# A change to a kernel

A Trainium2 kernel in Tile. Each change is traced through the code before it is run; then its result is given, and at the end why.

## The inputs

From the reference program:

~~~python
kernel_name = 'mk_adj_resnorm_d4_adj_512_889e3e'
~~~

The reference program's inputs, by name, type and shape:

~~~text
x: float32 [128, 128, 512]
adj: float32 [128, 128]
L0_gnn_weight: float32 [512, 512]
L0_gnn_bias: float32 [512]
L1_gnn_Wq: float32 [512, 512]
L1_gnn_Wk: float32 [512, 512]
L1_gnn_Wv: float32 [512, 512]
L2_gnn_W: float32 [512, 512]
L2_gnn_a: float32 [1024, 1]
L2_gnn_beta: float32 [1]
L3_gnn_b: float32 [128]
~~~

## The kernel

This version passes the check below.

~~~python
from contextlib import ExitStack
import concourse.bass as bass
import concourse.tile as tile
from concourse import mybir
from concourse.masks import make_identity
from concourse._compat import with_exitstack
FP = mybir.dt.float32
AF = mybir.ActivationFunctionType
ALU = mybir.AluOpType
AX = mybir.AxisListType
EPS = 1e-5
ALPHA = 0.2
class InOrder:
    def __init__(self, tc, engine):
        self.tc, self.engine = tc, engine
    def __getattr__(self, name):
        op = getattr(self.engine, name)
        return lambda *args, **kw: self.tc.keep_in_program_order(op(*args, **kw))
@with_exitstack
def kernel_body(
    ctx: ExitStack,
    tc: tile.TileContext,
    x: bass.AP,
    adj: bass.AP,
    w0: bass.AP,
    bias0: bass.AP,
    wq: bass.AP,
    wk: bass.AP,
    wv: bass.AP,
    w2: bass.AP,
    a2: bass.AP,
    beta: bass.AP,
    b3: bass.AP,
    out: bass.AP,
):
    nc = tc.nc
    pe, dve, act, pool = (InOrder(tc, e) for e in (nc.tensor, nc.vector, nc.scalar, nc.gpsimd))
    sync = InOrder(tc, nc.sync)
    B, N, D = x.shape
    P = 128
    assert N == P and D % P == 0
    K = D // P
    Q = P // 32
    H = D // 2
    G = 4
    NG = B // G
    WARM = 8
    assert B % G == 0 and K == 4
    const = ctx.enter_context(tc.tile_pool(name="const", bufs=1))
    data = ctx.enter_context(tc.tile_pool(name="data", bufs=2))
    work = ctx.enter_context(tc.tile_pool(name="work", bufs=1))
    small = ctx.enter_context(tc.tile_pool(name="small", bufs=4))
    psum = ctx.enter_context(tc.tile_pool(name="psum", bufs=1, space=bass.MemoryType.PSUM))
    dram = ctx.enter_context(tc.tile_pool(name="dram", bufs=2, space=bass.MemoryType.DRAM))
    def bank(name):
        return psum.tile([P, D], FP, tag="ps", name=name, bufs=3)
    def on_all(row, n):
        return bass.AP(tensor=row.tensor, offset=row.offset, ap=[[0, P], [1, n]])
    adj_sb = const.tile([P, P], FP)
    nc.sync.dma_start(adj_sb, adj)
    x1, x2, x3 = {}, {}, {}
    def load(g):
        x1[g] = data.tile([P, G, D], FP, tag="x1", name=f"x1_{g}", bufs=3)
        if g == 0:
            for b in range(G):
                nc.sync.dma_start(x1[g][:, b, :], x[b])
                if b == 1:
                    nc.sync.dma_start(bias_sb, on_all(bias0, D))
        else:
            sync.dma_start(x1[g], x[g * G : (g + 1) * G].rearrange("b n d -> n b d"))
    bias_sb = const.tile([P, D], FP)
    load(0)
    w0_sb = const.tile([P, K, D], FP)
    nc.scalar.dma_start(w0_sb, w0.rearrange("(k p) f -> p k f", p=P))
    wq_sb = work.tile([P, K, D], FP, tag="tv", name="wq_sb")
    nc.sync.dma_start(wq_sb, wq.rearrange("(k p) f -> p k f", p=P))
    wk_sb = work.tile([P, K, D], FP, tag="c", name="wk_sb")
    nc.sync.dma_start(wk_sb, wk.rearrange("(k p) f -> p k f", p=P))
    wv_sb = work.tile([P, K, D], FP, tag="xB", name="wv_sb")
    nc.sync.dma_start(wv_sb, wv.rearrange("(k p) f -> p k f", p=P))
    w2_sb = const.tile([P, K, D], FP)
    nc.sync.dma_start(w2_sb, w2.rearrange("(k p) f -> p k f", p=P))
    a_sb = data.tile([P, 2, D], FP, tag="x3", name="a_sb")
    nc.sync.dma_start(a_sb.rearrange("p s d -> p (s d)"), on_all(a2, 2 * D))
    beta_sb = const.tile([P, 1], FP)
    nc.sync.dma_start(beta_sb, on_all(beta, 1))
    b3_sb = const.tile([P, 1], FP)
    nc.sync.dma_start(b3_sb, b3.rearrange("(p o) -> p o", o=1))
    bias_halves = {0: bias_sb[:, :H], 2: bias_sb[:, H:]}
    ident = const.tile([P, P], FP)
    make_identity(nc, ident)
    for tag, n in (("r0", 2), ("r12", 1)):
        for i in range(n):
            r = psum.tile([P, 2, H], FP, tag=tag, name=f"first_{tag}_{i}", bufs=n)
            pe.matmul(r, ident, ident[:, None, :].to_broadcast([P, G, P]), start=True, stop=True)
    mhalf = const.tile([P, G], FP)
    dve.memset(mhalf, -0.5)
    adjT = const.tile([P, P], FP)
    pt = bank("p_adjT")
    pe.transpose(pt[:, :P], adj_sb, ident)
    dve.tensor_copy(adjT, pt[:, :P])
    warm = bank("p_warm")
    for i in range(WARM):
        pe.matmul(warm[:, :P], ident, ident, start=True, stop=True)
    adj_b = adj_sb[:, None, :].to_broadcast([P, G, P])
    adjT_b = adjT[:, None, :].to_broadcast([P, G, P])
    m_qk = const.tile([P, K, D], FP)
    wvT = const.tile([P, K, D], FP)
    wa = psum.tile([P, 2, D], FP, tag="wa", name="wa")
    wa_sum = const.tile([P, 2], FP)
    beta_i = const.tile([P, P], FP)
    beta_b = beta_i[:, None, :].to_broadcast([P, G, P])
    def weight_blocks(at, key, w, keep=0, tag=None):
        def blk(kh, ch):
            return w[:, 2 * kh : 2 * kh + 2, H * ch : H * ch + H]
        t = {}
        def factor(i):
            if i == 0:
                home, args = (const, {}) if tag is None else (data, dict(tag=tag))
                u = home.tile([P, 3 + keep, 2, H], FP, name=f"t_{key}", **args)
                t.update({2: u[:, 0], 3: u[:, 1], 4: u[:, 2]})
                t[1] = u[:, 3] if keep else blk(0, 1)
                bw[key] = {
                    1: blk(0, 0), 2: blk(1, 0), 3: blk(1, 1), 4: t[4], 5: t[1], 6: t[2], 7: t[3],
                }
            to, left, op, right = (
                (3, blk(1, 1), ALU.subtract, blk(0, 1)),
                (2, t[3], ALU.add, blk(0, 0)),
                (4, blk(1, 0), ALU.subtract, t[2]),
                (1, blk(0, 1), ALU.subtract, blk(0, 0)),
            )[i]
            dve.tensor_tensor(t[to], left, right, op)
        for i in range(4):
            emit(at[i], factor, i)
    bw = {}
    def prepare_v(c):
        pv = bank(f"p_wv{c}")
        for e in range(K):
            pe.transpose(pv[:, e * P : (e + 1) * P], wv_sb[:, e, c * P : (c + 1) * P], ident)
        act.copy(wvT[:, c, :], pv)
    col = const.tile([P, 2, K], FP)
    def prepare_dots(k):
        for i in range(2):
            scr = work.tile([P, D], FP, tag="scr", name=f"scr_wa_{i}_{k}", bufs=2)
            dve.scalar_tensor_tensor(
                scr,
                w2_sb[:, k, :],
                1.0,
                a_sb[:, i, :],
                op0=ALU.mult,
                op1=ALU.mult,
                accum_out=col[:, i, k : k + 1],
            )
    def prepare_rows():
        for i in range(2):
            for k in range(K):
                pe.transpose(
                    wa[:, i, k * P : (k + 1) * P],
                    col[:, i, k : k + 1].to_broadcast([P, P]),
                    ident,
                )
    pieces = []
    def emit(at, f, *args):
        pieces.append((at, lambda: f(*args)))
    def each(at, f):
        for b in range(len(at)):
            emit(at[b], f, b)
    def row(at, step, n=G):
        return [at + i * step for i in range(n)]
    TABLE = dict(
        load=[-20], y=row(0.5, 1), y_sums=row(4.3, 0.5), y_w=row(7, 1, 7),
        stats0=row(14.4, 0.4), norm0=[16.2], apply0=row(16.8, 0.33),
        turn=row(21.4, 1), turn_blocks=row(18.4, 0.6),
        move=row(20.5, 0.1), x_sums=row(25.3, 0.5), m=row(28, 1, 7), scores=row(36.5, 1),
        masked=[39.95], squares=[40.4], turn_rel=[40.3],
        move_rel=row(41.2, 0.1), inverse=[42.5], v=row(42, 1, 7), attend=row(50.6, 1),
        residual=row(51.0, 1), dots=[51.7, 53.8, 54.9, 55.6], norm1=[54.6], scale=[57.2],
        apply1=row(65.4, 0.33),
        spread=[57.3], leaky=[62.6], weighted=[62.9], greatest=[63.9], exps=[64.0],
        divide=[65.2], turn_att=[68.6], with_beta=[69.0], turn_blocks_2=[65.7], move_2=[65.8], gather=row(71.5, 1),
        z_sums=row(75.3, 0.5), z_w=row(77, 1, 7), exp=[86.0, 87.0, 96.0, 99.6],
        elu=[86.4, 87.4, 96.8, 100.3], norm2=[101.4], apply2=row(102.4, 0.33),
        widen=[104.2, 104.9, 105.6, 106.3], top=[104.7, 105.4, 106.1, 106.8],
        norm3=[107.4], apply3=row(108.4, 0.33), store=[109.8],
    )
    FIRST = {
        0: dict(stats0=row(15.8, 0.02), norm0=[15.95], apply0=row(18.0, 0.1), turn=row(20.4, 0.3),
                dots=row(57.8, 0.1), scale=[58.9], spread=[61.6]),
        1: dict(y=row(-9.5, 0.3), y_sums=row(-4.0, 0.1), apply0=row(18.0, 0.1), turn=row(20.3, 0.3),
                x_sums=row(22.5, 0.5)),
    }
    LAST = {
        NG - 3: dict(
            exp=[0.8, 10.5, 13.0, 18.0], elu=[4.4, 12.3, 17.2, 20.9], norm2=[23.3],
            apply2=row(24.6, 0.8), squares3=row(28.0, 0.8), widen=[44.7, 54.9, 55.0, 59.3],
            top=[45.6, 58.77, 58.78, 61.05], norm3=[64.32], apply3=row(66.0, 0.8), store=[69.0],
        ),
        NG - 2: dict(
            scale=[4.2], apply1=row(4.5, 0.9), spread=[6.9], leaky=[7.4], weighted=[9.0],
            greatest=[11.5], exps=[12.2], divide=[14.6], turn_att=[18.35], with_beta=[19.6],
            gather=row(33.1, 0.9), z_sums=row(37.0, 0.05),
            z_w=[37.2, 38.9, 41.0, 42.7, 44.9, 46.6, 48.3], exp=[50.3, 51.0, 53.0, 57.0],
            elu=[51.95, 54.2, 58.8, 64.35], norm2=[66.6], apply2=row(67.9, 0.8),
            widen=[69.3, 70.2, 74.5, 77.3], top=[74.3, 74.9, 76.2, 77.7], stats3=row(75.7, 0.05),
            norm3=[75.95], apply3=row(79.0, 0.8), store=[82.0],
        ),
        NG - 1: dict(
            m=[0.0, 1.73, 3.46, 5.2, 7.4, 9.1, 10.8], scores=row(12.7, 0.9), masked=[16.4],
            squares=[17.2], turn_rel=[20.3], inverse=[19.0],
            v=[16.7, 18.4, 20.6, 22.3, 24.0, 25.8, 27.5],
            attend=row(29.4, 0.86), residual=row(30.4, 0.87), stats1=row(33.9, 0.1),
            norm1=[34.3], dots=row(34.4, 0.1), scale=[42.7], apply1=row(39.0, 0.8),
            spread=[44.0], leaky=[44.1], weighted=[45.6],
            greatest=[47.0], exps=row(48.0, 0.6), divide=row(48.7, 0.6),
            turn_att=row(49.2, 0.6), with_beta=row(49.7, 0.6), gather=[50.0, 50.9, 55.2, 59.6],
            z_w=[51.8, 56.1, 60.4, 63.9], exp=[55.3, 59.6, 63.9, 67.5],
            elu=[56.5, 62.0, 67.5, 70.9], norm2=[58.75, 64.3, 69.8, 73.2],
            apply2=[60.2, 65.8, 71.3, 74.7], widen=[67.45, 68.4, 73.4, 76.0],
            stats3=[61.1, 66.65, 74.1, 76.5], norm3=[62.0, 67.45, 74.2, 76.6],
            top=[69.86, 73.25, 75.5, 77.0],
            apply3=[70.9, 74.3, 76.4, 78.0], store=[71.8, 75.2, 77.3, 78.9],
        ),
    }
    SLOT = 2.48
    LAST_M = 28.0 * (NG - 1) + 28
    def times(g):
        t = {key: [28.0 * g + v for v in at] for key, at in TABLE.items()}
        t.update({key: [28.0 * g + v for v in at] for key, at in FIRST.get(g, {}).items()})
        t.update({key: [LAST_M + v / SLOT for v in at] for key, at in LAST.get(g, {}).items()})
        return t
    ORDER = (1, 2, 6, 5, 7, 3, 4)
    REGION = {1: 0, 6: 0, 7: 0, 4: 0, 2: 1, 5: 2, 3: 2}
    BLOCK = {1: (0, 0), 2: (0, 0), 6: (0, 1), 3: (0, 1), 5: (1, 1), 7: (1, 1), 4: (1, 0)}
    def left_factors(at, s, aT, tag, name, keep):
        def blk(nh, kh):
            return s[aT][:, 2 * kh : 2 * kh + 2, 2 * P * nh : 2 * P * (nh + 1)]
        def first():
            sums = work.tile([P, 3 + keep, 2, 2 * P], FP, tag=tag, name=f"s_{name}")
            s1, s2, s4 = (sums[:, i] for i in range(3))
            s3 = sums[:, 3] if keep else blk(1, 0)
            s["f"] = {1: blk(0, 0), 2: blk(0, 1), 3: s4, 4: blk(1, 1), 5: s1, 6: s2, 7: s3}
            pool.tensor_tensor(s1, blk(1, 0), blk(1, 1), ALU.add)
        emit(at[0], first)
        emit(at[1], lambda: pool.tensor_tensor(s["f"][6], s["f"][5], blk(0, 0), ALU.subtract))
        emit(at[2], lambda: pool.tensor_tensor(s["f"][7], blk(0, 0), blk(1, 0), ALU.subtract))
        emit(at[3], lambda: pool.tensor_tensor(s["f"][3], blk(0, 1), s["f"][6], ALU.subtract))
    def by_rows(p, a, b, first):
        for j in range(2):
            for k in range(2):
                pe.matmul(
                    p[:, j, :],
                    a[:, k, j * P : (j + 1) * P],
                    b[:, k, :],
                    start=(first and j == 0 and k == 0),
                    stop=(j == 1 and k == 1),
                    skip_group_check=True,
                )
    def by_columns(p, a, b, first):
        for c in range(2):
            for k in range(2):
                pe.matmul(
                    p[:, c, :],
                    b[:, k, c * P : (c + 1) * P],
                    a[:, k, :],
                    start=(first and c == 0 and k == 0),
                    stop=(c == 1 and k == 1),
                    skip_group_check=True,
                )
    def product(at, name, mul, s, w, c, fresh, begin=None, before=None, lead=0.7):
        r = {}
        def fill(where):
            r[where] = region(where)
            act.copy(r[where], before[where][:, None, :].to_broadcast([P, 2, H]))
        def region(where):
            return psum.tile(
                [P, 2, H],
                FP,
                tag="r0" if where == 0 else "r12",
                name=f"r{where}_{name}",
                bufs=2 if where == 0 else 1,
            )
        def step(i):
            if i == 1 and begin is not None:
                begin()
            where = REGION[i]
            first = i in (1, 2, 5)
            if first and before is not None and where in before:
                first = False
            elif first:
                r[where] = region(where)
            mul(r[where], s["f"][i], bw[w][i], first)
        def out(i):
            p, dst = r[REGION[i]], c(*BLOCK[i])
            if fresh and i in (1, 6, 5, 4):
                act.copy(dst, p)
            else:
                dve.tensor_tensor(dst, p, dst, ALU.add)
        for n, i in enumerate(ORDER):
            if before is not None and i in (1, 5):
                emit(at[n] - (0.7 if i == 5 else lead), fill, REGION[i])
            emit(at[n], step, i)
            emit(at[n] + 0.72, out, i)
    def rows_of(t):
        return lambda nh, ch: t()[:, 2 * nh : 2 * nh + 2, H * ch : H * ch + H]
    def stats(s, g, b, t):
        if b == 0:
            s["mv"] = small.tile([P, G, 2], FP, tag="mv", name=f"mv_{g}", bufs=6)
        st = small.tile([P, 6], FP, tag="st", name=f"st_{g}_{b}")
        dve.bn_stats(st, t)
        dve.bn_aggr(s["mv"][:, b, :], st)
    def norm(at, apply_at, s, g, t):
        n = G // len(at)
        def spread(i):
            sl = slice(i * n, i * n + n)
            ve = small.tile([P, n], FP, tag=f"ve{n}", name=f"ve_{g}_{i}")
            dve.tensor_scalar(ve, s["mv"][:, sl, 1], EPS, None, op0=ALU.add)
            s["r", i] = small.tile([P, n], FP, tag=f"rstd{n}", name=f"rstd_{g}_{i}")
            pool.tensor_tensor(s["r", i], ve, mhalf[:, sl], ALU.pow)
        def shift(i):
            sl = slice(i * n, i * n + n)
            s["nm", i] = small.tile([P, n], FP, tag=f"nmean{n}", name=f"nmean_{g}_{i}")
            dve.scalar_tensor_tensor(
                s["nm", i], s["mv"][:, sl, 0], -1.0, s["r", i], op0=ALU.mult, op1=ALU.mult
            )
        def apply(b):
            i, j = b // n, b % n
            act.activation(
                t()[:, b, :],
                t()[:, b, :],
                AF.Identity,
                bias=s["nm", i][:, j : j + 1],
                scale=s["r", i][:, j : j + 1],
            )
        each(at, spread)
        for i in range(len(at)):
            emit(apply_at[i * n] - 0.1, shift, i)
        each(apply_at, apply)
    def layer0(g, t):
        s = {}
        def aggregate(b):
            if b == 0:
                s["yT"] = work.tile([P, K, G * P], FP, tag="aT_yz", name=f"yT_{g}")
            p = bank(f"p_y_{g}_{b}")
            for k in range(K):
                pe.matmul(
                    p[:, k * P : (k + 1) * P],
                    x1[g][:, b, k * P : (k + 1) * P],
                    adjT,
                    start=True,
                    stop=True,
                )
            act.copy(
                s["yT"][:, :, b * P : (b + 1) * P], p.rearrange("p (k n) -> p k n", k=K)
            )
        if g > 0:
            emit(t["load"][0], load, g)
        each(t["y"], aggregate)
        left_factors(t["y_sums"], s, "yT", "s_yz", f"y_{g}", 0)
        product(
            t["y_w"],
            f"y_{g}",
            by_rows,
            s,
            "0",
            rows_of(lambda: x1[g]),
            False,
            before=bias_halves,
            lead=4.4 if g == 0 else 0.7,
        )
        each(t["stats0"], lambda b: stats(s, f"0_{g}", b, x1[g][:, b, :]))
        norm(t["norm0"], t["apply0"], s, f"0_{g}", lambda: x1[g])
    def layer1(g, t):
        s = {}
        def turn_blocks(b):
            if b == 0:
                s["xB"] = work.tile([P, Q, K, G, P // Q], FP, tag="xB", name=f"xB_{g}")
                s["xT"] = work.tile([P, K, G * P], FP, tag="aT_x", name=f"xT_{g}")
            dve.transpose(
                s["xB"][:, :, :, b, :].rearrange("p q k u -> p k q u"),
                x1[g][:, b, :].rearrange("p (k q u) -> p k q u", k=K, q=Q),
            )
        def move(a):
            n = P // Q
            for q in range(Q):
                sync.dma_start(
                    s["xT"][q * n : (q + 1) * n].rearrange("p k (b n) -> p (k b) n", b=G)[
                        :, :, a * n : (a + 1) * n
                    ],
                    s["xB"][a * n : (a + 1) * n, q].rearrange("p k b n -> p (k b) n"),
                )
        def turn(b):
            if b == 0:
                s["xT"] = work.tile([P, K, G * P], FP, tag="aT_x", name=f"xT_{g}")
            p = bank(f"p_xT_{g}_{b}")
            for k in range(K):
                pe.transpose(
                    p[:, k * P : (k + 1) * P], x1[g][:, b, k * P : (k + 1) * P], ident
                )
            act.copy(
                s["xT"][:, :, b * P : (b + 1) * P], p.rearrange("p (k n) -> p k n", k=K)
            )
        def begin_middle():
            s["tT"] = work.tile([P, K, G * P], FP, tag="tv", name=f"tT_{g}")
        def middle_block(nh, ch):
            return s["tT"][:, 2 * ch : 2 * ch + 2, 2 * P * nh : 2 * P * (nh + 1)]
        def scores(b):
            if b == 0:
                s["p"] = bank(f"p_rel_{g}")
            for k in range(K):
                pe.matmul(
                    s["p"][:, b * P : (b + 1) * P],
                    s["tT"][:, k, b * P : (b + 1) * P],
                    s["xT"][:, k, b * P : (b + 1) * P],
                    start=(k == 0),
                    stop=(k == K - 1),
                )
        def masked():
            s["rel"] = work.tile([P, G, P], FP, tag="rel", name=f"rel_{g}", bufs=2)
            dve.tensor_tensor(
                s["rel"], s["p"].rearrange("p (b n) -> p b n", b=G), adjT_b, ALU.mult
            )
        def squares():
            s["n2"] = small.tile([P, G], FP, tag="n2", name=f"n2_{g}")
            for b in range(G):
                scr = work.tile([P, P], FP, tag="sq", name=f"sq_{g}_{b}", bufs=2)
                act.activation(
                    scr, s["rel"][:, b, :], AF.Square, accum_out=s["n2"][:, b : b + 1]
                )
        def turn_rel():
            s["relB"] = work.tile([P, 2, Q, 2 * P // Q], FP, tag="relB", name=f"relB_{g}")
            s["relT"] = work.tile([P, 2, 2 * P], FP, tag="relT", name=f"relT_{g}")
            for b in range(G):
                dve.transpose(
                    s["relB"][:, b // 2].rearrange("p q (u j) -> p q u j", j=2)[:, :, :, b % 2],
                    s["rel"][:, b, :].rearrange("p (q u) -> p q u", q=Q),
                )
        def turn_last():
            p = bank(f"p_relT_{g}")
            for b in range(G):
                pe.transpose(p[:, b * P : (b + 1) * P], s["rel"][:, b, :], ident)
            s["relT"] = work.tile([P, 2, 2 * P], FP, tag="relT", name=f"relT_{g}")
            act.copy(
                s["relT"].rearrange("p h (n j) -> p h j n", j=2),
                p.rearrange("p (h j n) -> p h j n", h=2, j=2),
            )
        def move_rel(a):
            n = P // Q
            for q in range(Q):
                sync.dma_start(
                    s["relT"][q * n : (q + 1) * n, :, 2 * a * n : 2 * (a + 1) * n],
                    s["relB"][a * n : (a + 1) * n, :, q, :],
                )
        def inverse():
            s["rn"] = small.tile([P, G], FP, tag="rn", name=f"rn_{g}")
            pool.tensor_tensor(s["rn"], s["n2"], mhalf, ALU.pow)
        def begin_values():
            s["v"] = work.tile([P, G, D], FP, tag="tv", name=f"v_{g}")
        def attend(b):
            s["o", b] = bank(f"p_o1_{g}_{b}")
            pe.matmul(
                s["o", b],
                s["relT"][:, b // 2, :].rearrange("p (n j) -> p n j", j=2)[:, :, b % 2],
                s["v"][:, b, :],
                start=True,
                stop=True,
            )
        def residual(b):
            if b == 0:
                x2[g] = data.tile([P, G, D], FP, tag="x2", name=f"x2_{g}")
            dve.scalar_tensor_tensor(
                x2[g][:, b, :],
                s["o", b],
                s["rn"][:, b : b + 1],
                x1[g][:, b, :],
                op0=ALU.mult,
                op1=ALU.add,
            )
            if g < NG - 1:
                stats(s, f"1_{g}", b, x2[g][:, b, :])
        def dots(b):
            if b == 0:
                s["d"] = small.tile([P, 2, G], FP, tag="d12", name=f"d12_{g}")
            for i in range(2):
                scr = work.tile([P, D], FP, tag="scr", name=f"scr_{g}_{b}_{i}", bufs=2)
                dve.scalar_tensor_tensor(
                    scr,
                    x2[g][:, b, :],
                    1.0,
                    wa[:, i, :],
                    op0=ALU.mult,
                    op1=ALU.mult,
                    accum_out=s["d"][:, i, b : b + 1],
                )
        def scale_dots():
            for i in range(2):
                dve.scalar_tensor_tensor(
                    s["d"][:, i, :],
                    s["mv"][:, :, 0],
                    wa_sum[:, i : i + 1],
                    s["d"][:, i, :],
                    op0=ALU.mult,
                    op1=ALU.add,
                )
            dve.tensor_tensor(
                s["d"], s["d"], s["r", 0][:, None, :].to_broadcast([P, 2, G]), ALU.mult
            )
            s12[g] = s["d"]
        if g < 2:
            each(t["turn"], turn)
        else:
            each(t["turn_blocks"], turn_blocks)
            each(t["move"], move)
        left_factors(t["x_sums"], s, "xT", "s_x", f"x_{g}", 1)
        product(t["m"], f"m_{g}", by_columns, s, "m", middle_block, True, begin_middle)
        each(t["scores"], scores)
        emit(t["masked"][0], masked)
        emit(t["squares"][0], squares)
        if g < NG - 1:
            emit(t["turn_rel"][0], turn_rel)
            each(t["move_rel"], move_rel)
        else:
            emit(t["turn_rel"][0], turn_last)
        emit(t["inverse"][0], inverse)
        product(t["v"], f"v_{g}", by_rows, s, "v", rows_of(lambda: s["v"]), True, begin_values)
        each(t["attend"], attend)
        each(t["residual"], residual)
        if g == NG - 1:
            each(t["stats1"], lambda b: stats(s, f"1_{g}", b, x2[g][:, b, :]))
        each(t["dots"], dots)
        emit(t["scale"][0], scale_dots)
        norm(t["norm1"], t["apply1"], s, f"1_{g}", lambda: x2[g])
    s12 = {}
    def layer2(g, t):
        s = {}
        late = g >= NG - 2
        def spread():
            if late or g == 0:
                p = bank(f"p_s2_{g}")
                for b in range(G):
                    pe.transpose(
                        p[:, b * P : (b + 1) * P],
                        s12[g][:, 1, b : b + 1].to_broadcast([P, P]),
                        ident,
                    )
                s["s2"] = p.rearrange("p (b n) -> p b n", b=G)
            else:
                line = dram.tile([P, G], FP, tag="s2", name=f"s2d_{g}")
                sync.dma_start(line, s12[g][:, 1, :])
                wide = work.tile([P, P, G], FP, tag="s2", name=f"s2_{g}")
                sync.dma_start(
                    wide.rearrange("p n b -> p (n b)"),
                    line.rearrange("n b -> (n b)")[None, :].to_broadcast([P, P * G]),
                )
                s["s2"] = wide.rearrange("p n b -> p b n")
        def leaky():
            e = work.tile([P, G, P], FP, tag="e", name=f"e_{g}")
            dve.tensor_tensor(
                e,
                s["s2"],
                s12[g][:, 0, :, None].to_broadcast([P, G, P]),
                ALU.add,
            )
            dve.scalar_tensor_tensor(e, e, ALPHA, e, op0=ALU.mult, op1=ALU.max)
            s["e"] = e
        def weighted():
            pool.tensor_tensor(s["e"], s["e"], adj_b, ALU.mult)
        def greatest():
            s["nm"] = small.tile([P, G], FP, tag="nm", name=f"nm_{g}")
            dve.tensor_reduce(s["nm"], s["e"], AX.X, ALU.max, negate=True)
        def exps(i):
            if i == 0:
                s["sums"] = small.tile([P, G], FP, tag="sums", name=f"sums_{g}")
            for b in range(i * n, i * n + n):
                act.activation(
                    s["e"][:, b, :],
                    s["e"][:, b, :],
                    AF.Exp,
                    bias=s["nm"][:, b : b + 1],
                    accum_out=s["sums"][:, b : b + 1],
                )
        def divide(i):
            rs = small.tile([P, n], FP, tag=f"rs{n}", name=f"rs_{g}_{i}")
            dve.reciprocal(rs, s["sums"][:, i * n : i * n + n])
            if not late:
                for b in range(G):
                    e = s["e"][:, b, :]
                    dve.scalar_tensor_tensor(
                        e, e, rs[:, b : b + 1], beta_i, op0=ALU.mult, op1=ALU.add
                    )
                return
            e = s["e"][:, i * n : i * n + n, :]
            engine = pool if n == G else dve
            engine.tensor_tensor(e, e, rs[:, :, None].to_broadcast([P, n, P]), ALU.mult)
        def turn_att(i):
            if i == 0:
                s["p"] = bank(f"p_eT_{g}")
            for b in range(i * n, i * n + n):
                pe.transpose(s["p"][:, b * P : (b + 1) * P], s["e"][:, b, :], ident)
        def with_beta(i):
            if i == 0:
                s["eT"] = work.tile([P, G, P], FP, tag="eT", name=f"eT_{g}")
            dve.tensor_tensor(
                s["eT"][:, i * n : i * n + n, :],
                s["p"].rearrange("p (b n) -> p b n", b=G)[:, i * n : i * n + n, :],
                beta_b[:, i * n : i * n + n, :],
                ALU.add,
            )
        def turn_blocks():
            s["eB"] = work.tile([P, Q, G, P // Q], FP, tag="eB", name=f"eB_{g}")
            dve.transpose(
                s["eB"].rearrange("p q b u -> p b q u"),
                s["e"].rearrange("p b (q u) -> p b q u", q=Q),
            )
        def move():
            m = P // Q
            blocks = dram.tile([P, Q, G * m], FP, tag="eB", name=f"eBd_{g}")
            sync.dma_start(blocks, s["eB"].rearrange("p q b u -> p q (b u)"))
            eT = work.tile([P, Q, G, m], FP, tag="eT", name=f"eT_{g}")
            for q in range(Q):
                sync.dma_start(
                    eT[q * m : (q + 1) * m].rearrange("p a b u -> p a (b u)"),
                    blocks.rearrange("(a j) q n -> q j a n", a=Q)[q],
                )
            s["eT"] = eT.rearrange("p a b u -> p b a u")
        def gather(b):
            if b == 0:
                s["zT"] = work.tile([P, K, G * P], FP, tag="aT_yz", name=f"zT_{g}")
            p = bank(f"p_z_{g}_{b}")
            for k in range(K):
                pe.matmul(
                    p[:, k * P : (k + 1) * P],
                    x2[g][:, b, k * P : (k + 1) * P],
                    s["eT"][:, b, :],
                    start=True,
                    stop=True,
                )
            act.copy(
                s["zT"][:, :, b * P : (b + 1) * P], p.rearrange("p (k n) -> p k n", k=K)
            )
        def begin():
            s["c"] = work.tile([P, G, D], FP, tag="c", name=f"c_{g}")
            for b in range(G):
                s["c", b] = s["c"][:, b, :]
        def direct(b):
            s["c", b] = psum.tile([P, D], FP, tag="r0", name=f"c_{g}_{b}", bufs=2)
            for k in range(K):
                pe.matmul(
                    s["c", b],
                    s["zT"][:, k, b * P : (b + 1) * P],
                    w2_sb[:, k, :],
                    start=(k == 0),
                    stop=(k == K - 1),
                )
        def exp(b):
            s["m", b] = work.tile([P, D], FP, tag="m", name=f"m_{g}_{b}", bufs=3)
            act.activation(s["m", b], s["c", b], AF.Exp)
        def elu(b):
            if b == 0:
                if g < NG - 1:
                    x3[g] = data.tile([P, G, D], FP, tag="x3", name=f"x3_{g}")
                else:
                    x3[g] = work.tile([P, G, D], FP, tag="xB", name=f"x3_{g}")
            x = x3[g][:, b, :]
            dve.scalar_tensor_tensor(
                x, s["c", b], 0.0, x2[g][:, b, :], op0=ALU.max, op1=ALU.add
            )
            dve.scalar_tensor_tensor(x, s["m", b], 1.0, x, op0=ALU.min, op1=ALU.add)
            stats(s, f"2_{g}", b, x)
        n = G // len(t["exps"])
        emit(t["spread"][0], spread)
        emit(t["leaky"][0], leaky)
        emit(t["weighted"][0], weighted)
        emit(t["greatest"][0], greatest)
        each(t["exps"], exps)
        each(t["divide"], divide)
        if late:
            each(t["turn_att"], turn_att)
            each(t["with_beta"], with_beta)
        else:
            emit(t["turn_blocks_2"][0], turn_blocks)
            emit(t["move_2"][0], move)
        each(t["gather"], gather)
        if g < NG - 1:
            left_factors(t["z_sums"], s, "zT", "s_yz", f"z_{g}", 0)
            product(t["z_w"], f"z_{g}", by_rows, s, "2", rows_of(lambda: s["c"]), True, begin)
        else:
            each(t["z_w"], direct)
        each(t["exp"], exp)
        each(t["elu"], elu)
        norm(t["norm2"], t["apply2"], s, f"2_{g}", lambda: x3[g])
    def layer3(g, t):
        s = {}
        def widen(b):
            s["a", b] = bank(f"p_a_{g}_{b}")
            pe.matmul(s["a", b], adjT, x3[g][:, b, :], start=True, stop=True)
        def squares(b):
            if b == 0:
                for key in ("sq", "sum", "top", "r"):
                    s[key] = small.tile([P, G], FP, tag=f"l3_{key}", name=f"{key}_{g}", bufs=2)
            scr = work.tile([P, D], FP, tag="scr3", name=f"scr3_{g}_{b}")
            act.activation(scr, x3[g][:, b, :], AF.Square, accum_out=s["sq"][:, b : b + 1])
        def top(b):
            x = x3[g][:, b, :]
            mx = small.tile([P, 1], FP, tag="mx", name=f"mx_{g}_{b}")
            dve.tensor_reduce(mx, s["a", b], AX.X, ALU.max)
            tp = s["top"][:, b : b + 1]
            act.activation(tp, mx, AF.Relu, bias=b3_sb)
            act.activation(x, x, AF.Identity, bias=tp, accum_out=s["sum"][:, b : b + 1])
        def spread(i):
            sl = slice(i * n, i * n + n)
            s["mean", i] = small.tile([P, n], FP, tag=f"l3_mean{n}", name=f"mean3_{g}_{i}")
            dve.tensor_scalar(s["mean", i], s["sum"][:, sl], -1.0 / D, None, op0=ALU.mult)
            d = small.tile([P, n], FP, tag=f"l3_d{n}", name=f"d3_{g}_{i}")
            dve.tensor_tensor(d, s["mean", i], s["top"][:, sl], ALU.add)
            dve.scalar_tensor_tensor(d, d, -1.0, d, op0=ALU.mult, op1=ALU.mult)
            dve.tensor_scalar(s["sq"][:, sl], s["sq"][:, sl], 1.0 / D, EPS, op0=ALU.mult, op1=ALU.add)
            dve.tensor_tensor(d, d, s["sq"][:, sl], ALU.add)
            pool.tensor_tensor(s["r"][:, sl], d, mhalf[:, sl], ALU.pow)
        def shift(i):
            sl = slice(i * n, i * n + n)
            dve.tensor_tensor(s["mean", i], s["mean", i], s["r"][:, sl], ALU.mult)
        def apply(b):
            x = x3[g][:, b, :]
            act.activation(
                x,
                x,
                AF.Identity,
                bias=s["mean", b // n][:, b % n : b % n + 1],
                scale=s["r"][:, b : b + 1],
            )
        def store(i):
            for b in range(i * n, i * n + n):
                sync.dma_start(out[g * G + b], x3[g][:, b, :])
        def spread_early(i):
            sl = slice(i * n, i * n + n)
            ve = small.tile([P, n], FP, tag=f"ve{n}", name=f"ve3_{g}_{i}")
            dve.tensor_scalar(ve, s["mv"][:, sl, 1], EPS, None, op0=ALU.add)
            s["r", i] = small.tile([P, n], FP, tag=f"l3_r{n}", name=f"r3_{g}_{i}")
            pool.tensor_tensor(s["r", i], ve, mhalf[:, sl], ALU.pow)
        def top_late(b):
            if b == 0:
                s["top"] = small.tile([P, G], FP, tag="l3_top", name=f"top_{g}", bufs=2)
            mx = small.tile([P, 1], FP, tag="mx", name=f"mx_{g}_{b}")
            dve.tensor_reduce(mx, s["a", b], AX.X, ALU.max)
            tp = s["top"][:, b : b + 1]
            dve.tensor_scalar(tp, mx, b3_sb, 0.0, op0=ALU.add, op1=ALU.max)
        def shift_late(i):
            sl = slice(i * n, i * n + n)
            s["mean", i] = small.tile([P, n], FP, tag=f"l3_mean{n}", name=f"mean3_{g}_{i}")
            m = s["mean", i]
            dve.tensor_tensor(m, s["mv"][:, sl, 0], s["top"][:, sl], ALU.add)
            dve.tensor_tensor(m, s["top"][:, sl], m, ALU.subtract)
            dve.tensor_tensor(m, m, s["r", i], ALU.mult)
        def apply_late(b):
            x = x3[g][:, b, :]
            act.activation(
                x,
                x,
                AF.Identity,
                bias=s["mean", b // n][:, b % n : b % n + 1],
                scale=s["r", b // n][:, b % n : b % n + 1],
            )
        n = G // len(t["store"])
        each(t["widen"], widen)
        if g < NG - 2:
            squared = t.get("squares3", [v - 0.1 for v in t["widen"]])
            each(squared, squares)
            each(t["top"], top)
            each(t["norm3"], spread)
            for i in range(len(t["norm3"])):
                emit(t["apply3"][i * n] - 0.1, shift, i)
            each(t["apply3"], apply)
        else:
            each(t["stats3"], lambda b: stats(s, f"3_{g}", b, x3[g][:, b, :]))
            each(t["norm3"], spread_early)
            each(t["top"], top_late)
            for i in range(len(t["norm3"])):
                emit(t["top"][i * n + n - 1] + 0.01, shift_late, i)
            each(t["apply3"], apply_late)
        each(t["store"], store)
    emit(
        6.0,
        lambda: dve.tensor_tensor(
            bias_halves[2], bias_halves[2], bias_halves[0], ALU.subtract
        ),
    )
    weight_blocks(row(-1, 0), "0", w0_sb)
    weight_blocks([11.85, 11.86, 12.85, 12.86], "k", wk_sb, 1, "x2")
    qk = {"qT": wq_sb}
    left_factors(row(12.0, 0.1), qk, "qT", "s_x", "q", 1)
    product(row(14, 1, 7), "qk", by_rows, qk, "k", rows_of(lambda: m_qk), True)
    weight_blocks([19.8, 19.81, 20.9, 20.91], "m", m_qk)
    each(row(21.0, 0.1), prepare_v)
    each([29.8, 30.4, 34.0, 34.5], prepare_dots)
    emit(34.9, lambda: dve.tensor_scalar(beta_i, ident, beta_sb, None, op0=ALU.mult))
    weight_blocks(row(36.0, 1.0), "v", wvT)
    emit(49.0, prepare_rows)
    emit(57.76, lambda: dve.tensor_reduce(wa_sum, wa, AX.X, ALU.add, negate=True))
    weight_blocks(row(72.3, 0.1), "2", w2_sb, 1)
    for g in range(NG):
        for layer in (layer0, layer1, layer2, layer3):
            layer(g, times(g))
    for _, f in sorted(pieces, key=lambda p: p[0]):
        f()
_INS = ['x', 'adj', 'L0_gnn_weight', 'L0_gnn_bias', 'L1_gnn_Wq', 'L1_gnn_Wk', 'L1_gnn_Wv',
        'L2_gnn_W', 'L2_gnn_a', 'L2_gnn_beta', 'L3_gnn_b']
_OUTS = [((128, 128, 512), 'float32')]
def kernel(**inputs):
    import numpy as _np
    import concourse.bacc as _bacc
    import concourse.tile as _tile
    from concourse import mybir as _mybir
    from concourse.bass_utils import run_bass_kernel_spmd as _run
    nc = _bacc.Bacc("TRN2", target_bir_lowering=False, num_devices=1)
    arrays, args = {}, []
    for name in _INS:
        a = _np.ascontiguousarray(inputs[name])
        arrays[f"in_{name}_dram"] = a
        args.append(nc.dram_tensor(f"in_{name}_dram", a.shape, _mybir.dt.from_np(a.dtype), kind="ExternalInput").ap())
    for i, (shape, dtype) in enumerate(_OUTS):
        dt = _mybir.dt.from_np(_np.dtype(dtype))
        args.append(nc.dram_tensor(f"out_{i}_dram", shape, dt, kind="ExternalOutput").ap())
    with _tile.TileContext(nc) as tc:
        kernel_body(tc, *args)
    r = _run(nc, [arrays], core_ids=[0])
    got = tuple(r.results[0][f"out_{i}_dram"] for i in range(len(_OUTS)))
    return got[0]
~~~

## The check

Each version is built for the chip and then run in the instruction-level simulator with its race detector on. The run must end, and the outputs must be finite and agree with the reference within bounds. A version can fail by a data race, a semaphore race, a deadlock, NaN or inf, wrong values, a read of memory that it has not written, or a refusal by the build. The simulator fills memory that was never written with NaN and refuses most reads of bytes that still belong to an earlier tile. Tile gives a tile its slot at its first write; tiles of one tag take their slots in the order in which the code first writes them, while other ready work may be reordered; a deadlock over slots is found when the kernel is built.

## Change 1, to the kernel above

~~~diff
--- before.py
+++ after.py
@@ -53,7 +53,7 @@
     psum = ctx.enter_context(tc.tile_pool(name="psum", bufs=1, space=bass.MemoryType.PSUM))
     dram = ctx.enter_context(tc.tile_pool(name="dram", bufs=2, space=bass.MemoryType.DRAM))
     def bank(name):
-        return psum.tile([P, D], FP, tag="ps", name=name, bufs=3)
+        return psum.tile([P, D], FP, tag="ps", name=name, bufs=2)
     def on_all(row, n):
         return bass.AP(tensor=row.tensor, offset=row.offset, ap=[[0, P], [1, n]])
     adj_sb = const.tile([P, P], FP)
@@ -80,7 +80,7 @@
     nc.sync.dma_start(wv_sb, wv.rearrange("(k p) f -> p k f", p=P))
     w2_sb = const.tile([P, K, D], FP)
     nc.sync.dma_start(w2_sb, w2.rearrange("(k p) f -> p k f", p=P))
-    a_sb = data.tile([P, 2, D], FP, tag="x3", name="a_sb")
+    a_sb = data.tile([P, 2, D], FP, tag="x3", name="a_sb", bufs=1)
     nc.sync.dma_start(a_sb.rearrange("p s d -> p (s d)"), on_all(a2, 2 * D))
     beta_sb = const.tile([P, 1], FP)
     nc.sync.dma_start(beta_sb, on_all(beta, 1))
@@ -130,9 +130,23 @@
                 (1, blk(0, 1), ALU.subtract, blk(0, 0)),
             )[i]
             dve.tensor_tensor(t[to], left, right, op)
+        def inner():
+            b = blk(1, 0)
+            quad = {(k, c): b[:, k, c * P : (c + 1) * P] for k in range(2) for c in range(2)}
+            v = const.tile([P, 3 + keep, P], FP, name=f"u_{key}")
+            u = {2: v[:, 0], 3: v[:, 1], 4: v[:, 2], 1: v[:, 3] if keep else quad[0, 1]}
+            dve.tensor_tensor(u[3], quad[1, 1], quad[0, 1], ALU.subtract)
+            dve.tensor_tensor(u[2], u[3], quad[0, 0], ALU.add)
+            dve.tensor_tensor(u[4], quad[1, 0], u[2], ALU.subtract)
+            dve.tensor_tensor(u[1], quad[0, 1], quad[0, 0], ALU.subtract)
+            bw_inner[key] = {
+                1: quad[0, 0], 2: quad[1, 0], 3: quad[1, 1], 4: u[4], 5: u[1], 6: u[2], 7: u[3],
+            }
         for i in range(4):
             emit(at[i], factor, i)
-    bw = {}
+        if tag is None:
+            emit(at[3], inner)
+    bw, bw_inner = {}, {}
     def prepare_v(c):
         pv = bank(f"p_wv{c}")
         for e in range(K):
@@ -141,7 +155,7 @@
     col = const.tile([P, 2, K], FP)
     def prepare_dots(k):
         for i in range(2):
-            scr = work.tile([P, D], FP, tag="scr", name=f"scr_wa_{i}_{k}", bufs=2)
+            scr = work.tile([P, D], FP, tag="scr", name=f"scr_wa_{i}_{k}")
             dve.scalar_tensor_tensor(
                 scr,
                 w2_sb[:, k, :],
@@ -171,13 +185,13 @@
         load=[-20], y=row(0.5, 1), y_sums=row(4.3, 0.5), y_w=row(7, 1, 7),
         stats0=row(14.4, 0.4), norm0=[16.2], apply0=row(16.8, 0.33),
         turn=row(21.4, 1), turn_blocks=row(18.4, 0.6),
-        move=row(20.5, 0.1), x_sums=row(25.3, 0.5), m=row(28, 1, 7), scores=row(36.5, 1),
+        move=row(20.5, 0.1), x_sums=row(25.3, 0.5), m=row(28, 1, 7), scores=row(35.5, 1),
         masked=[39.95], squares=[40.4], turn_rel=[40.3],
         move_rel=row(41.2, 0.1), inverse=[42.5], v=row(42, 1, 7), attend=row(50.6, 1),
         residual=row(51.0, 1), dots=[51.7, 53.8, 54.9, 55.6], norm1=[54.6], scale=[57.2],
         apply1=row(65.4, 0.33),
         spread=[57.3], leaky=[62.6], weighted=[62.9], greatest=[63.9], exps=[64.0],
-        divide=[65.2], turn_att=[68.6], with_beta=[69.0], turn_blocks_2=[65.7], move_2=[65.8], gather=row(71.5, 1),
+        divide=[65.2], turn_att=[68.6], with_beta=[69.0], turn_blocks_2=[65.7], move_2=[65.8], gather=row(70.5, 1),
         z_sums=row(75.3, 0.5), z_w=row(77, 1, 7), exp=[86.0, 87.0, 96.0, 99.6],
         elu=[86.4, 87.4, 96.8, 100.3], norm2=[101.4], apply2=row(102.4, 0.33),
         widen=[104.2, 104.9, 105.6, 106.3], top=[104.7, 105.4, 106.1, 106.8],
@@ -231,7 +245,7 @@
     ORDER = (1, 2, 6, 5, 7, 3, 4)
     REGION = {1: 0, 6: 0, 7: 0, 4: 0, 2: 1, 5: 2, 3: 2}
     BLOCK = {1: (0, 0), 2: (0, 0), 6: (0, 1), 3: (0, 1), 5: (1, 1), 7: (1, 1), 4: (1, 0)}
-    def left_factors(at, s, aT, tag, name, keep):
+    def left_factors(at, s, aT, tag, name, keep, inner=False):
         def blk(nh, kh):
             return s[aT][:, 2 * kh : 2 * kh + 2, 2 * P * nh : 2 * P * (nh + 1)]
         def first():
@@ -244,6 +258,19 @@
         emit(at[1], lambda: pool.tensor_tensor(s["f"][6], s["f"][5], blk(0, 0), ALU.subtract))
         emit(at[2], lambda: pool.tensor_tensor(s["f"][7], blk(0, 0), blk(1, 0), ALU.subtract))
         emit(at[3], lambda: pool.tensor_tensor(s["f"][3], blk(0, 1), s["f"][6], ALU.subtract))
+        def inner_sums():
+            a = {
+                (j, k): s[aT][:, 2 + k, j * P : (j + 1) * P] for j in range(2) for k in range(2)
+            }
+            v = work.tile([P, 4, P], FP, tag=tag + "i", name=f"si_{name}")
+            s1, s2, s3, s4 = (v[:, i] for i in range(4))
+            pool.tensor_tensor(s1, a[1, 0], a[1, 1], ALU.add)
+            pool.tensor_tensor(s2, s1, a[0, 0], ALU.subtract)
+            pool.tensor_tensor(s3, a[0, 0], a[1, 0], ALU.subtract)
+            pool.tensor_tensor(s4, a[0, 1], s2, ALU.subtract)
+            s["fi"] = {1: a[0, 0], 2: a[0, 1], 3: s4, 4: a[1, 1], 5: s1, 6: s2, 7: s3}
+        if inner:
+            emit(at[3] + 0.01, inner_sums)
     def by_rows(p, a, b, first):
         for j in range(2):
             for k in range(2):
@@ -266,7 +293,39 @@
                     stop=(c == 1 and k == 1),
                     skip_group_check=True,
                 )
-    def product(at, name, mul, s, w, c, fresh, begin=None, before=None, lead=0.7):
+    SMALL = (
+        (1.0, (1, 2), 1.3, (((0, 0), 0), ((0, 0), 1))),
+        (2.3, (6, 5), 2.6, (((0, 1), 0), ((1, 1), 2))),
+        (3.3, (7,), 3.8, (((1, 1), 0),)),
+        (4.9, (3, 4), 5.1, (((0, 1), 2), ((1, 0), 0))),
+    )
+    WITH_SMALL = {1: (0.0, 0.72), 6: (1.2, 1.95), 5: (2.4, 3.1), 7: (3.4, 4.3), 3: (5.0, 5.72), 4: (6.0, 6.72)}
+    def inner_product(at, name, mul, s, w, c):
+        columns = mul is by_columns
+        q = {}
+        def step(n):
+            if n == 0:
+                q["p"] = psum.tile([P, Q, P], FP, tag="pi", name=f"pi_{name}", bufs=1)
+            for i in SMALL[n][1]:
+                a, b = s["fi"][i], bw_inner[w][i]
+                pe.matmul(
+                    q["p"][:, {2: 1, 5: 2, 3: 2}.get(i, 0), :],
+                    b if columns else a,
+                    a if columns else b,
+                    start=(i == 1),
+                    stop=True,
+                    skip_group_check=True,
+                )
+        def out(n):
+            for (j, h), i in SMALL[n][3]:
+                dst = c(0, 0)
+                x, y = (h, j) if columns else (j, h)
+                dst = dst[:, x, y * P : (y + 1) * P]
+                dve.tensor_tensor(dst, q["p"][:, i, :], dst, ALU.add)
+        for n in range(len(SMALL)):
+            emit(at + SMALL[n][0], step, n)
+            emit(at + SMALL[n][2], out, n)
+    def product(at, name, mul, s, w, c, fresh, begin=None, before=None, lead=0.7, inner=False):
         r = {}
         def fill(where):
             r[where] = region(where)
@@ -295,6 +354,14 @@
                 act.copy(dst, p)
             else:
                 dve.tensor_tensor(dst, p, dst, ALU.add)
+        if inner:
+            inner_product(at[0], name, mul, s, w, c)
+            for i, (begins, ends) in WITH_SMALL.items():
+                if before is not None and i in (1, 5):
+                    emit(at[0] + begins - lead, fill, REGION[i])
+                emit(at[0] + begins, step, i)
+                emit(at[0] + ends, out, i)
+            return
         for n, i in enumerate(ORDER):
             if before is not None and i in (1, 5):
                 emit(at[n] - (0.7 if i == 5 else lead), fill, REGION[i])
@@ -352,10 +419,11 @@
             act.copy(
                 s["yT"][:, :, b * P : (b + 1) * P], p.rearrange("p (k n) -> p k n", k=K)
             )
+        inner = g >= 2
         if g > 0:
             emit(t["load"][0], load, g)
         each(t["y"], aggregate)
-        left_factors(t["y_sums"], s, "yT", "s_yz", f"y_{g}", 0)
+        left_factors(t["y_sums"], s, "yT", "s_yz", f"y_{g}", 0, inner)
         product(
             t["y_w"],
             f"y_{g}",
@@ -366,6 +434,7 @@
             False,
             before=bias_halves,
             lead=4.4 if g == 0 else 0.7,
+            inner=inner,
         )
         each(t["stats0"], lambda b: stats(s, f"0_{g}", b, x1[g][:, b, :]))
         norm(t["norm0"], t["apply0"], s, f"0_{g}", lambda: x1[g])
@@ -481,7 +550,7 @@
             if b == 0:
                 s["d"] = small.tile([P, 2, G], FP, tag="d12", name=f"d12_{g}")
             for i in range(2):
-                scr = work.tile([P, D], FP, tag="scr", name=f"scr_{g}_{b}_{i}", bufs=2)
+                scr = work.tile([P, D], FP, tag="scr", name=f"scr_{g}_{b}_{i}")
                 dve.scalar_tensor_tensor(
                     scr,
                     x2[g][:, b, :],
@@ -510,8 +579,11 @@
         else:
             each(t["turn_blocks"], turn_blocks)
             each(t["move"], move)
-        left_factors(t["x_sums"], s, "xT", "s_x", f"x_{g}", 1)
-        product(t["m"], f"m_{g}", by_columns, s, "m", middle_block, True, begin_middle)
+        inner = 1 <= g < NG - 1
+        left_factors(t["x_sums"], s, "xT", "s_x", f"x_{g}", 1, inner)
+        product(
+            t["m"], f"m_{g}", by_columns, s, "m", middle_block, True, begin_middle, inner=inner
+        )
         each(t["scores"], scores)
         emit(t["masked"][0], masked)
         emit(t["squares"][0], squares)
@@ -521,7 +593,10 @@
         else:
             emit(t["turn_rel"][0], turn_last)
         emit(t["inverse"][0], inverse)
-        product(t["v"], f"v_{g}", by_rows, s, "v", rows_of(lambda: s["v"]), True, begin_values)
+        product(
+            t["v"], f"v_{g}", by_rows, s, "v", rows_of(lambda: s["v"]), True, begin_values,
+            inner=inner,
+        )
         each(t["attend"], attend)
         each(t["residual"], residual)
         if g == NG - 1:
@@ -656,8 +731,10 @@
             act.activation(s["m", b], s["c", b], AF.Exp)
         def elu(b):
             if b == 0:
-                if g < NG - 1:
-                    x3[g] = data.tile([P, G, D], FP, tag="x3", name=f"x3_{g}")
+                if g < NG - 2:
+                    x3[g] = data.tile([P, G, D], FP, tag="x3", name=f"x3_{g}", bufs=1)
+                elif g < NG - 1:
+                    x3[g] = work.tile([P, G, D], FP, tag="tv", name=f"x3_{g}")
                 else:
                     x3[g] = work.tile([P, G, D], FP, tag="xB", name=f"x3_{g}")
             x = x3[g][:, b, :]
@@ -681,8 +758,11 @@
             emit(t["move_2"][0], move)
         each(t["gather"], gather)
         if g < NG - 1:
-            left_factors(t["z_sums"], s, "zT", "s_yz", f"z_{g}", 0)
-            product(t["z_w"], f"z_{g}", by_rows, s, "2", rows_of(lambda: s["c"]), True, begin)
+            left_factors(t["z_sums"], s, "zT", "s_yz", f"z_{g}", 0, not late)
+            product(
+                t["z_w"], f"z_{g}", by_rows, s, "2", rows_of(lambda: s["c"]), True, begin,
+                inner=not late,
+            )
         else:
             each(t["z_w"], direct)
         each(t["exp"], exp)
~~~

### Trace

1. The hunks in order:
 - `bank`: tag "ps" goes from 3 PSUM slots to 2.
 - `a_sb`: tag "x3" goes to 1 slot.
 - `weight_blocks`: `inner` adds const tiles `u_{key}` and the dict `bw_inner`.
 - `prepare_dots`, and later `dots`: tag "scr" drops to the pool's one slot.
 - `TABLE`: `scores` moves from 36.5 to 35.5, `gather` from 71.5 to 70.5.
 - `left_factors`: `inner_sums`, with tags "s_yzi" and "s_xi".
 - `inner_product`: tables `SMALL` and `WITH_SMALL`, and PSUM tag "pi". `product` takes `inner`.
 - layers 0 to 2 set `inner`. `x3` for g = NG-2 moves to tag "tv", and earlier groups use one "x3" slot.

2. PSUM space. "ps" has 2 banks, "r0" 2, "r12" 1, `wa` ([P,2,512] fp32, 4 KiB) 2, "pi" ([P,4,128] fp32, 2 KiB) 1. The sum is 8, and the Trainium skill's PSUM page gives 8 banks per partition. It fits.

3. SBUF space, bytes per partition.
 - const: 512×4 + 2048 + 8192×4 + 6144×3 + 8192 = 63488, plus new `u_` tiles 1536×3 + 2048 = 6656, giving 70144.
 - data: x1 24576, x2 16384, x3 8192, giving 49152.
 - work: 40960 for tv, c, xB, aT_yz and aT_x; s_yz 6144; s_x 8192; the two new tags 4096; scr 2048; rel 4096; sq 1024; six 2048 tiles 12288; m 6144; scr3 2048. Total 87040.
 - The sum is 206336. Small tiles at 32 bytes a slot come to about 3.2 KB, so about 209500 against about 208 KiB. The net change from the passing code is only +512. It fits on this count.

4. Inner product arithmetic. Is the accumulation in "pi" sound? Only i=1 has `start=(i == 1)`, which clears the bank's bits. Region 0 then takes 1, 6, 7, 4; region 1 takes 2; region 2 takes 5, 3. First writes to regions 1 and 2 find clear bits and overwrite; the others add. The columns are disjoint, one of the idioms on the PSUM page. The factor table matches the outer one: `3: s4, 5: s1, 6: s2, 7: s3`. `out(0)` at +1.3 adds to `c(0, 0)` after the outer product 1 wrote it at +0.72. Outer product 2 is absent from `WITH_SMALL`, which is exactly what the small product replaces. For `by_columns`, operands swap and `dst[:, x, ...]` uses (h, j). This closes.

5. Producers of new names. `bw_inner["m"]` is set near 20.91 and first used at 57 (g=1). "v" is set at 39 and used from 70; "2" is set at 72.6 and used from 77; "0" is set at 2 and used by g=2 at 63. `s["fi"]` is set at `at[3] + 0.01`, before each product. `pool.tensor_tensor` in `inner_sums` reads and writes SBUF only, so the PSUM ban on that engine is respected. No read comes early.

6. "pi" lifetimes. Each spans +1.0 to +5.1 after a product start; starts modulo 28 are 0 (m), 7 (y), 14 (v), 21 (z). No two overlap.

7. Moved pieces. `scores` at 35.5 follows the last middle output at 34.72. `gather` at 70.5 writes tag "aT_yz" after group g+2's last y product at 69 in steady state. Both close.

8. One "x3" slot. x3_g is first written at 28g+86.4; x3_{g-1} is stored at 28g+81.8. At the tail NG = 128/4 = 32 and LAST_M = 896: x3_28 is stored at 893.8, x3_29 is first written at 896 + 4.4/2.48 = 897.8. x3_30 in "tv" starts at tail offset 51.95; v_31 is last read by `attend` at 31.98. This closes.

9. "ps" in steady state, two slots. Which tiles stay open across pieces? Modulo 28: `p_rel` 7.5 to 11.95; widen 20.2–20.7, 20.9–21.4, 21.6–22.1, 22.3–22.8; attend 22.6–23.0, 23.6–24.0, 24.6–25.0, 25.6–26.0. At most two are open (22.6 to 22.8), and the y and z banks open and close within one piece away from these. Two slots suffice here. The first groups' turns and `p_s2_0` (61.6 to 62.6) meet no pair either.

10. "ps" at the tail, offsets in v before division by SLOT. NG-3 (g=29) has `widen=[44.7, 54.9, 55.0, 59.3]` and `top=[45.6, 58.77, 58.78, 61.05]`. So a_29_1 and a_29_2 are open from 54.9 and 55.0 until 58.77 and 58.78. NG-1 (g=31) has `gather=[50.0, 50.9, 55.2, 59.6]`. At 55.2, `p = bank(f"p_z_{g}_{b}")` for b=2 is a third live bank tile. With three slots it had its own; with two it must wait for a_29_1 or a_29_2 to be released.

11. Can the vector queue reach `dve.tensor_reduce(mx, s["a", b], AX.X, ALU.max)` at 58.77 without the blocked gather? The pieces between that matter here are, in order:
 - 55.2 gather_31 b=2: `pe.matmul` into p_z_31_2, then `act.copy(s["zT"]...)`.
 - 55.3 exp_31 b=0: `act.activation(s["m", b], s["c", b], AF.Exp)`.
 - 56.5 elu_31 b=0: `dve.scalar_tensor_tensor(x, s["m", b], 1.0, x, ...)`.
 - 58.77 top_29 b=1, the reader of a_29_1; 58.78 that of a_29_2.
 `act`, `dve` and `pe` are all `InOrder`, and each op goes through `keep_in_program_order`. The Exp at 55.3 therefore stays behind the copy at 55.2 on the scalar engine. The elu at 56.5 needs that Exp's `s["m", 0]`, and top_29 stays behind elu on the vector engine.

12. The cycle: matmul p_z_31_2 waits for a slot; either slot waits for top_29 (b=1 or 2); top_29 waits behind elu_31 b=0; elu waits for Exp b=0; Exp waits behind the copy of p_z_31_2; the copy waits for the matmul. Could an earlier tile free a slot instead? p_eT_31 closed at 51.5 and p_z_31_1 at 50.9, so their two slots are exactly what a_29_1 and a_29_2 took. Nothing else of "ps" is open, and the diff leaves these `LAST` rows untouched. The cycle stands.

13. Later places are also tight: at 70.2 a_31_1, a_30_0 and a_30_1 are wanted together, again sized for three. These come after the cycle.

14. Weighing: the small product, space and new names hold up. The drop of "ps" to two slots meets three live banks at offset 55.2, with program order forced on all three engines, so no schedule avoids it. The forecast is a slot deadlock, expected when the kernel is built.

Verdict before the run: it deadlocks (chance of passing: 4 in 100).

### Result

The version deadlocked.

~~~text
DeadlockException: Deadlock detected!
Tile p_z_31_2_17542 (needed by I-17543, InstMatmult from kernel.py::18) is waiting for a slot of tag 'ps' of pool 'psum' (bufs=2); all of that tag's slots are held by p_a_29_1_17538, p_a_29_2_17540.
If the tiles on a line above must be live at the same time, raise bufs= for their tag or give some of them another tag.
  line 903, in kernel: with _tile.TileContext(nc) as tc:
~~~

## Trying a fix

Steps 10 and 12 found p_z_31_2 behind p_a_29_1 and p_a_29_2; step 13's triples remain too. "pi" is idle by then. Separately, step 4 missed that without `keep`, u[1] overwrites quad[0, 1], inside outer factor 2, which groups without `inner` read.

~~~diff
--- before.py
+++ after.py
@@ -134,6 +134,6 @@
             b = blk(1, 0)
             quad = {(k, c): b[:, k, c * P : (c + 1) * P] for k in range(2) for c in range(2)}
-            v = const.tile([P, 3 + keep, P], FP, name=f"u_{key}")
-            u = {2: v[:, 0], 3: v[:, 1], 4: v[:, 2], 1: v[:, 3] if keep else quad[0, 1]}
+            v = const.tile([P, 4, P], FP, name=f"u_{key}")
+            u = {2: v[:, 0], 3: v[:, 1], 4: v[:, 2], 1: v[:, 3]}
             dve.tensor_tensor(u[3], quad[1, 1], quad[0, 1], ALU.subtract)
             dve.tensor_tensor(u[2], u[3], quad[0, 0], ALU.add)
@@ -772,5 +772,12 @@
         s = {}
         def widen(b):
-            s["a", b] = bank(f"p_a_{g}_{b}")
+            spare = (g, b) in ((NG - 3, 1), (NG - 1, 1), (NG - 1, 2))
+            s["a", b] = psum.tile(
+                [P, D],
+                FP,
+                tag="pi" if spare else "ps",
+                name=f"p_a_{g}_{b}",
+                bufs=1 if spare else 2,
+            )
             pe.matmul(s["a", b], adjT, x3[g][:, b, :], start=True, stop=True)
         def squares(b):
~~~

The last "pi" product ends at 894.1, before the tail. There a_29_1, a_31_1 and a_31_2 live at 54.9-58.77, 68.4-73.25 and 73.4-75.5, so one slot serves them and "ps" holds at most two tiles. PSUM stays at eight banks. Separate u[1] tiles keep factor 2 intact but add 1536 bytes, about 211040 of about 208 KiB in all. Space is the main risk, then a hidden value fault. Chance of passing: 84 in 100.

The patched version passed the check.

The pass confirms that three tail banks in the idle "pi" slot leave "ps" enough room, and that the space fits the build; the patched version was not run on a chip. The patch cures the slot cycle and keeps the two-slot `bank`. It gives up 1536 bytes per partition for separate u[1] tiles. No run tested the u[1] hunk alone, so it rests on the code.

## Why change 1 failed

The rule comes from the slot rule and the code: if every slot of a tag is held by tiles whose releasing readers stand, through kept engine orders and data dependences, behind the first write of the tile that waits, no schedule exists. Before the change the same tail times were safe because `bufs=3` gave the third live bank its own slot.

The code has a second rule, which the first run stopped too early to test: a block may be overwritten in place only when nobody still has to read its old value. The outer `t[1] = blk(0, 1)` is safe, since `blk(0, 1)` is no outer factor. The change copied this into `quad[0, 1]`, half of the columns of one row block of `blk(1, 0)`, which `bw[key]` still holds as factor 2. For "0", "m" and "v", with `keep` 0, products without `inner` multiply by it. Before the change nothing wrote that block after its values were formed.

On a chip. The build stops while the instructions are being ordered, so no program exists and nothing reaches a chip.

The trace in hindsight. Steps 10 to 12 decided the first run.

Step 4 ends "This closes", but the arithmetic closes only where factor 2 survives: with `keep` 0 the in-place u[1] alters it for y of groups 0 and 1 and for m and v of groups 0 and 31. That is read from the code, not shown by a run.

Step 5 is false in part: `"0" is set at 2` should be -1, since `row(-1, 0)` has step 0. Its `used by g=2 at 63`, "v" `used from 70` and "2" `used from 77` name product starts; the first small product comes 1.0 later, at 64, 71 and 78. The conclusion that each factor precedes its use survives.

Step 14's "the small product, space and new names hold up" is too wide for the same reason as step 4. Step 13's later crowding was not reached by the first run. In the patched version a_31_1 and a_31_2 go to "pi", which leaves a_30_0 and a_30_1 the two "ps" slots. The pass covers space and values for the patched version, not for the failing one.

To carry over. When a change lowers the `bufs` of a tag whose tiles stay open across scheduled pieces, list the open intervals in the special tail tables too. At each point with more live tiles than slots, follow the kept engine orders and the data dependences to see whether the releasing readers of all the slots sit behind the waiting writer. When a change copies an in-place update, list every later reader of the old bytes, those of the groups left on the old path included.
